# A change to a kernel

A Trainium2 kernel in raw Bass. Each change is traced through the code before it is run; then its result is given, and at the end why.

## The inputs

From the reference program:

~~~python
kernel_name = 'mk_adaln_d2_jaxref_r8_3ce3ea'
~~~

The reference program's inputs, by name, type and shape:

~~~text
L0_attn_x: float32 [16, 256, 128]
L0_attn_Wq: float32 [128, 128]
L0_attn_bq: float32 [128]
L0_attn_Wk: float32 [128, 128]
L0_attn_bk: float32 [128]
L0_attn_Wv: float32 [128, 128]
L0_attn_bv: float32 [128]
L0_attn_Wpos: float32 [128, 128]
L0_attn_Wout: float32 [128, 128]
L0_attn_bout: float32 [128]
L0_attn_u_bias: float32 [16, 8]
L0_attn_v_bias: float32 [16, 8]
L0_attn_ln_gamma: float32 [128]
L0_attn_ln_beta: float32 [128]
L0_ffn_router_w: float32 [8, 128]
L0_ffn_w_gate: float32 [8, 256, 128]
L0_ffn_w_up: float32 [8, 256, 128]
L0_ffn_w_down: float32 [8, 128, 256]
L0_c: float32 [16, 128]
L0_wmod: float32 [128, 768]
L1_attn_wq: float32 [128, 128]
L1_attn_bq: float32 [128]
L1_attn_wk: float32 [128, 128]
L1_attn_bk: float32 [128]
L1_attn_wv: float32 [128, 128]
L1_attn_bv: float32 [128]
L1_attn_wo: float32 [128, 128]
L1_attn_bo: float32 [128]
L1_ffn_w_gate: float32 [352, 128]
L1_ffn_w_up: float32 [352, 128]
L1_ffn_w_down: float32 [128, 352]
L1_c: float32 [16, 128]
L1_wmod: float32 [128, 768]
~~~

## The kernel

This version passes the check below. Parts that the changes do not touch are left out, as marked.

~~~python
import itertools
from contextlib import ExitStack
import numpy as np
import concourse.bass as bass
from concourse import mybir
F32 = mybir.dt.float32
F16 = mybir.dt.float16
I32 = mybir.dt.int32
ALU = mybir.AluOpType
ACT = mybir.ActivationFunctionType
AX_X = mybir.AxisListType.X
B, T, D = 16, 256, 128
H, DH = 16, 8
N = B * T
NT = N // 128
# ... lines 16 to 25 left out
BANKS = (0, 4, 1, 5, 2, 6, 3, 7)
# ... lines 27 to 54 left out
def adaln_program(nc, a, out):
# ... lines 56 to 69 left out
    with outer:
# ... lines 71 to 78 left out
        PS = outer.enter_context(nc.psum_tensor("PS", [128, 8, 512], F32))
# ... lines 80 to 144 left out
        HN2 = sb("HN2", [128, NT, D], F32, l1)
# ... lines 146 to 155 left out
        CT = [sb(f"CT{j}", [128, 512], F32, l1) for j in range(2)]
        l1.close()
        ff = ExitStack()
        HN3 = sb("HN3", [128, NT, D], F32, ff)
        XQ = sb("XQ", [128, NT, D], F32, ff)
        QS = [t.bitcast(F32) for t in (XX[:, 0:2 * N], XX[:, 2 * N:4 * N])]
        AM = [sb(f"AM{j}", [128, NT * 8], F32, ff) for j in range(3)]
        SGP = sb("SGP", [128, 2, FF], F32, ff)
        HQ = [sb(f"HQ{j}", [128, 2, FF], F32, ff) for j in range(2)]
        XT = [sb(f"XT{j}", [128, 2, 128], F32, ff) for j in range(2)]
        HT = [sb(f"HT{j}", [128, 2, 3, 128], F32, ff) for j in range(2)]
        YB = [sb(f"YB{j}", [128, 2, 128], F32, ff) for j in range(2)]
        pair_buffers = [[QS[j][:, 2 * FF * v:2 * FF * (v + 1)].rearrange("p (k s) -> p k s", s=16) for j in range(2)]
                        + [AM[j][:, 2 * FF // 16 * v:2 * FF // 16 * (v + 1)] for j in range(3)] for v in range(2)]
        gate_up = PS[:, 0:4, 0:FF].rearrange("p (u w) f -> p u w f", w=2)
        UNITS = [(2 * m, 2) for m in range(PAIRS - 1)] + [(NT - 2, 1), (NT - 1, 1)]
        U = len(UNITS)
        ff.close()
        ld_con, ld_pos, ld_w, ld_col = (sem(s) for s in ("ld_con", "ld_pos", "ld_w", "ld_col"))
        ld_x = [sem(f"ld_x{q}") for q in range(4)]
        ld_c = sem("ld_c")
        ld_mod = [sem(f"ld_mod{l}") for l in range(2)]
        dve, pool, act_s, pe_s = sem("dve_step"), sem("pool_step"), sem("act_step"), sem("pe_step")
        khi_first, k_first, khi_out, k_out, qvb_out, qv_out, qu_out, pos_out, ones_set, w_low, hb_done, hi_done, x_high, f_round, l_tr, l_ev, root_done, centred, scale_done, mod_ready, bias_done, o_mul, l_mul = (sem(s) for s in ("khi_first", "k_first", "khi_out", "k_out", "qvb_out", "qv_out", "qu_out", "pos_out", "ones_set", "w_low", "hb_done", "hi_done", "x_high", "f_round", "l_tr", "l_ev", "root_done", "centred", "scale_done", "mod_ready", "bias_done", "o_mul", "l_mul"))
        weights_ready, cmbt, acc_free, moe_added, loop_dve = (sem(s) for s in (
            "weights_ready", "cmbt", "acc_free", "moe_added", "loop_dve"))
        h_even, h_odd, gate_dve, norm_dve, lg_read = (sem(s) for s in ("h_even", "h_odd", "gate_dve", "norm_dve", "lg_read"))
        loop_per = [0]
        pre_ready, gap_ready, l_kkm, f_xt, f_q = (sem(s) for s in ("pre_ready", "gap_ready", "l_kkm", "f_xt", "f_q"))
        pe_prep, prep_done = sem("pe_prep"), sem("prep_done")
        h_ready, t_done, t_evac = sem("h_ready"), sem("t_done"), sem("t_evac")
        var_ready, rstd_ready = sem("var_ready"), sem("rstd_ready")
        proj, high_done, stage, v_mm, v_done = (sem(s) for s in ("proj", "high_done", "stage", "v_mm", "v_done"))
        zeroed = sem("zeroed")
        x_in = [sem(f"x_in{p}") for p in range(2)]
        y_in = [sem(f"y_in{p}") for p in range(2)]
        max_mm, max_done, neg_ready = (sem(s) for s in ("max_mm", "max_done", "neg_ready"))
        neg_in = [sem(f"neg_in{i}") for i in range(2)]
        st_mm, exp_done, pv_mm, ev_done = (sem(s) for s in ("st_mm", "exp_done", "pv_mm", "ev_done"))
        den_out, den_in, rec_ready, rec_out, rec_in, norm_done, num_out = (sem(s) for s in (
            "den_out", "den_in", "rec_ready", "rec_out", "rec_in", "norm_done", "num_out"))
        t_den_out, t_den_in, t_rec_out, t_rec_in, t_norm, t_num_out = (sem(s) for s in (
            "t_den_out", "t_den_in", "t_rec_out", "t_rec_in", "t_norm", "t_num_out"))
        o_in, o_mm, o_add = sem("o_in"), sem("o_mm"), sem("o_add")
        ld_moe, ld_l1, ld_ff = (sem(s) for s in ("ld_moe", "ld_l1", "ld_ff"))
        m_tr, m_ev, lg_mm, cmb = sem("m_tr"), sem("m_ev"), sem("lg_mm"), sem("cmb")
        gu_mm, sg_done, h_done, y_mm, acc_done = (sem(s) for s in ("gu_mm", "sg_done", "h_done", "y_mm", "acc_done"))
        l_q, l_ex, l_qd, l_kv, l_kvd, l_kk, l_kkd = (sem(s) for s in (
            "l_q", "l_ex", "l_qd", "l_kv", "l_kvd", "l_kk", "l_kkd"))
        l_nd, l_ndd, l_o, l_od = (sem(s) for s in ("l_nd", "l_ndd", "l_o", "l_od"))
        f_w, f_tr, f_ev, f_gu, f_sg, f_h, f_ht, f_hv, f_y, f_out = (sem(s) for s in (
            "f_w", "f_tr", "f_ev", "f_gu", "f_sg", "f_h", "f_ht", "f_hv", "f_y", "f_out"))
        f_ye, f_yg, x_round, f_xtr, f_wround = (sem(s) for s in ("f_ye", "f_yg", "x_round", "f_xtr", "f_wround"))
        stored = sem("stored")
        l_feat, stored_last = sem("l_feat"), sem("stored_last")
        block = outer.enter_context(nc.Block())
        x_tok = a["L0_attn_x"].rearrange("b (n l) d -> l b n d", l=IL)
        out_tok = out.rearrange("b (n l) d -> l b n d", l=IL)
        def projection(c):
            kind, chunk = (1, c) if c < 4 else (0, c - 4) if c < 12 else (1, c - 8) if c < 16 else (2, c - 16)
            return kind, chunk, banks[c % 6]
        def natural(c, part):
            kind, chunk, bank = projection(c)
            to = NAT[2 * kind + part][:, 512 * chunk:512 * chunk + 512]
            if kind == 1:
                return to.rearrange("p (i b) -> p i b", b=B), bank.rearrange("p (b i) -> p i b", b=B)
            return to, bank
# ... lines 223 to 229 stand in the diff
        X_FIRST, X_LOADS = (16 * (12 + 12 + 2), 16 * (8 + 8 + 2)), 16 * (8 + 8 + 2)
        Y_LOADS = 16 * (8 + 16 + 2)
        def key_row(b):
            return 8 * (4 * (b % 4) + b // 4)
        @block.sync
        def _(sp):
            sp.dma_start(CON[:, C_BD:], consts[:, C_BD:]).then_inc(ld_con, 16)
            for l in range(2):
                sp.dma_start(CTR[0:16, l, :], a[f"L{l}_c"]).then_inc(ld_c, 16)
            def quarter(q):
                for l in range(IL):
                    sp.dma_start(R2[B * l:B * (l + 1), 8 * q:8 * q + 8, :], x_tok[l][:, 8 * q:8 * q + 8]).then_inc(ld_x[q], 16)
            sp.dma_start(WMOD[0], a["L0_wmod"]).then_inc(ld_mod[0], 16)
            quarter(0)
            quarter(1)
            sp.dma_start(WMOD[1], a["L1_wmod"]).then_inc(ld_mod[1], 16)
            quarter(2)
            for i, w in enumerate(("Wq", "Wk", "Wv", "Wpos", "Wout")):
                sp.dma_start(WN[:, i, :], a["L0_attn_" + w]).then_inc(ld_w, 16)
            quarter(3)
            for i, v in enumerate(("bq", "bk", "u_bias", "v_bias", "ln_gamma", "ln_beta")):
                src = a["L0_attn_" + v]
                src = src.rearrange("(p o) -> p o", o=1) if len(src.shape) == 1 else \
                    src.rearrange("h (d o) -> (h d) o", o=1)
                sp.dma_start(COL[:, i:i + 1], src).then_inc(ld_col, 16)
            sp.dma_start(CON[:, :C_BD], consts[:, :C_BD]).then_inc(ld_pos, 16)
            for dst, v in ((BVR, "bv"), (BOUT, "bout")):
                sp.dma_start(dst[:, :], a["L0_attn_" + v].partition_broadcast(128)).then_inc(ld_col, 16)
            def positions(h):
                p = h % 2
                src = pos_d[h]
                window = bass.AP(src.tensor, src.offset, [[64, 4], [512, 3 * DH], [1, 319]])
                sp.dma_start(TB[p][0:96, 0:319], window).then_inc(x_in[p], 16)
            def maximum_positions(h):
                p = h % 2
                src = pos_d[h, 0]
                window = bass.AP(src.tensor, src.offset, [[32, 8], [512, DH], [1, 287]])
                sp.dma_start(TM[p][0:64, 0:287], window).then_inc(y_in[p], 16)
            def key_operands(h):
                sp.dma_start(KC[h % 2][0:96, :, :].rearrange("p c j -> p (c j)"),
                             k4_d[h].rearrange("w k d x -> (w k d) x")).then_inc(x_in[h % 2], 16)
            def maximum_keys(h):
                sp.dma_start(KM[h % 2][:, :], khi_d[DH * h:DH * h + DH, :].rearrange("d (n j) -> n d j", n=B))\
                    .then_inc(y_in[h % 2], 16)
            def maximum_queries(h, src):
                for s in range(8):
                    sp.dma_start(YP[h % 2][8 * (7 - s):8 * (7 - s) + 8, :].rearrange("p (b s a) -> p s b a", b=B, s=8)[:, s],
                                 src.rearrange("p (b s a) -> p s b a", b=B, s=8)[:, s]).then_inc(y_in[h % 2], 16)
            def first_position_queries(h):
                p, rows = h % 2, slice(DH * h, DH * h + DH)
                for j in range(4):
                    cols = slice(1024 * (3 - j), 1024 * (3 - j) + 1024)
                    for k, part in enumerate(PARTS):
                        to = 24 * j + 8 * k
                        sp.dma_start(XP[p][to:to + 8, cols], NAT[NAT_QV + part][rows, cols]).then_inc(x_in[p], 16)
            def first_content_queries(h):
                p, rows = h % 2, slice(DH * h, DH * h + DH)
                for w in range(4):
                    for k, part in enumerate(PARTS):
                        to = 24 * w + 8 * k
                        sp.dma_start(XC[p][to:to + 8, :].rearrange("p (c w i) -> p w c i", c=4, w=4)[:, w],
                                     NAT[NAT_QU + part][rows, :].rearrange("p (c w i) -> p w c i", c=4, w=4)[:, w]).then_inc(x_in[p], 16)
            def score_queries(h):
                p = h % 2
                both, high = qv_d[h].rearrange("k d x -> (k d) x"), qv_d[h, 0]
                for j in range(4):
                    cols = slice(1024 * (3 - j), 1024 * (3 - j) + 1024)
# ... lines 297 to 401 left out
        def _(gp):
# ... lines 403 to 571 left out
        def _(act):
# ... lines 573 to 582 left out
            def transposed_quarter(q):
                for c in (2 * q, 2 * q + 1):
                    act.wait_ge(t_done, c + 1)
                    A(BY_BATCH[:, :, 32 * c:32 * c + 32], banks[4 + c % 2].rearrange("p (i b) -> p b i", b=B), ACT.Identity,
                      bias=COL[:, 5:6], scale=COL[:, 4:5]).then_inc(t_evac, 1)
# ... lines 588 to 628 left out
            for h in range(H):
                for u in range(8):
                    jt, up = u // 4, u % 4
                    act.wait_ge(st_mm, 8 * h + u + 1)
                    if up == 0 and h:
                        act.wait_ge(pv_mm, 2 * h + jt - 1)
# ... lines 635 to 639 left out
                    A(P[jt][:, 1024 * up:1024 * up + 1024].rearrange("p (k x) -> p k x", k=2), ST[u % 2], ACT.Exp).then_inc(exp_done, 1)
# ... lines 641 to 659 left out
            for c in range(8):
                if c >= 2:
                    act.wait_ge(o_mm, c - 1)
                A(OB[c % 2].rearrange("p (q a b) -> p q a b", q=4, a=8), NUM[:, c % 2::2, c // 2], ACT.Copy).then_inc(o_in, 1)
            def centre_tiles(n, dst, tiles):
                act.wait_ge(rstd_ready, turn(n, tiles[0] // 8))
                for t in tiles:
                    last = A(dst[:, t, :], R2[:, t, :], ACT.Identity, bias=LN[:, 3, t:t + 1], scale=LN[:, 2, t:t + 1])
                    if t % 4 == 3:
                        last.then_inc(centred, 1)
            def expert_input(c):
                act.wait_ge(t_done, 8 + c + 1)
                A(XH[:, 0, 512 * c:512 * c + 512], banks[6 + c % 2], ACT.Copy).then_inc(t_evac, 1)
            def linear_input(c):
                act.wait_ge(t_done, 16 + c + 1)
                A(BY_BATCH[:, :, 32 * c:32 * c + 32], banks[6 + c % 2].rearrange("p (i b) -> p b i", b=B), ACT.Copy)\
                    .then_inc(t_evac, 1)
            def feed_weights(part):
                act.wait_ge(f_tr, part + 1)
                if part == 0:
                    A(WGU, PS[:, 6:8, 0:FF], ACT.Copy).then_inc(f_ev, 1)
                else:
                    A(WD1[:, 0:2, :], banks[6][:, 0:256].rearrange("p (c d) -> p c d", c=2), ACT.Copy)
                    A(WD1[0:96, 2, :], banks[6][0:96, 256:384], ACT.Copy).then_inc(f_ev, 1)
            def high_hidden(tc, k):
                act.wait_ge(hb_done, 16 * tc + k + 3)
                act.wait_ge(y_mm, 8 * tc + k // 2 + 1)
                A(HH[k % 4][:, 0, :], HB[k % 2][:, :], ACT.Copy).then_inc(hi_done, 1)
            def beside(tc, k):
                if tc == 0 and 4 <= k < 8:
                    centre_tiles(3, HN1, range(24 + 2 * (k - 4), 26 + 2 * (k - 4)))
                elif tc == 0 and k in (11, 12):
                    expert_input(k - 7)
                elif tc == 1 and k in (2, 3):
                    expert_input(k + 4)
                elif tc == 4 and k in (6, 10):
                    feed_weights(k // 4 - 1)
                elif tc in (3, 5, 7):
                    q = (tc - 3) // 2
                    if 1 <= k < 5:
                        centre_tiles(4, HN2, range(8 * q + 2 * (k - 1), 8 * q + 2 * k))
                    elif k in (13, 15):
                        linear_input(2 * q + (k - 13) // 2)
            centre_tiles(3, HN1, range(0, 8))
            centre_tiles(3, HN1, range(8, 16))
            expert_input(0)
            expert_input(1)
            centre_tiles(3, HN1, range(16, 24))
            expert_input(2)
            expert_input(3)
            for tc in range(8):
                for k in range(16):
                    act.wait_ge(gu_mm, 16 * tc + k + 1)
                    act.wait_ge(hb_done, 16 * tc + k + 1)
                    A(SG[k % 2][:, :], banks[k % 2][:, :], ACT.Silu, scale=1.0 / WS).then_inc(sg_done, 1)
                    if k:
                        high_hidden(tc, k - 1)
                    beside(tc, k)
                high_hidden(tc, 15)
            act.wait_ge(ld_l1, 128)
            def query_parts(c):
                n = feature("q", c)
                act.wait_ge(l_q, c + 1)
                if n >= 2:
                    act.wait_ge(l_feat, n - 1)
                A(EX[n % 2][:, :], banks[c % 2], ACT.Exp, bias=BQ1)
                A(RL[n % 2][:, :], banks[c % 2], ACT.Relu, bias=BQ1).then_inc(l_ex, 1)
# ... lines 727 to 750 stand in the diff
            def stationary(m):
                v, (t, n) = m % 2, UNITS[m]
                act.wait_ge(f_xtr, m + 1)
                if m >= 2:
                    act.wait_ge(f_gu, m - 1)
                A(XT[v][:, 0:n, :], banks[7][:, 0:128 * n].rearrange("p (u t) -> p u t", u=n), ACT.Copy).then_inc(f_xt, 1)
            def silu_gate(m):
                act.wait_ge(f_gu, m + 1)
                n = UNITS[m][1]
                A(SGP[:, 0:n, :], gate_up[:, 0:n, 0], ACT.Silu).then_inc(f_sg, 1)
            def evacuate_hidden(m):
                v = m % 2
                act.wait_ge(f_ht, m + 1)
                if m >= 2:
                    act.wait_ge(f_y, m - 1)
                n = UNITS[m][1]
                t = PS[:, 4:6, 0:384].rearrange("p u (c t) -> p u c t", c=3)
                A(HT[v][:, 0:n, 0:2, :], t[:, 0:n, 0:2], ACT.Copy)
                A(HT[v][0:96, 0:n, 2, :], t[0:96, 0:n, 2], ACT.Copy).then_inc(f_hv, 1)
            def evacuate_output(m):
                v = m % 2
                act.wait_ge(f_y, m + 1)
                if m >= 2:
                    act.wait_ge(f_out, m - 1)
                n = UNITS[m][1]
                A(YB[v][:, 0:n, :], banks[6][:, 0:128 * n].rearrange("p (u d) -> p u d", u=n), ACT.Copy).then_inc(f_ye, 1)
            for q in range(3):
                centre_tiles(5, HN3, range(8 * q, 8 * q + 8))
            stationary(0)
            stationary(1)
            centre_tiles(5, HN3, range(24, 32))
            A(ZR[:, 0:1], LN[:, 5, 0:1], ACT.Silu)
            silu_gate(0)
            stationary(2)
            for m in range(U + 2):
                if m + 1 < U:
                    silu_gate(m + 1)
                if m >= 2:
                    evacuate_output(m - 2)
                if 1 <= m <= U:
                    evacuate_hidden(m - 1)
                if m + 3 < U:
                    stationary(m + 3)
            act.wait_ge(f_out, U)
            for l in range(IL // 2, IL):
                act.dma_start(out_tok[l][:, NT - 1:, :], R2[B * l:B * (l + 1), NT - 1:, :]).then_inc(stored_last, 16)
            act.wait_ge(stored_last, 16 * IL // 2)
        @block.tensor
        def _(pe):
            mm, tr = nc.tensor.matmul, nc.tensor.transpose
            pe.wait_ge(ld_con, 16)
            pe.wait_ge(ld_c, 32)
            for l in range(2):
                last = tr(banks[l][:, 0:16], CTR[0:16, l, :], ident[0:16, 0:16])
            last.then_inc(pe_prep, 1)
            pe.wait_ge(prep_done, 1)
            for l in range(2):
                pe.wait_ge(ld_mod[l], 16)
                mm(banks[2 * l], CTR[:, l, :], WMOD[l][:, 0:512], start=True, stop=True)
                mm(banks[2 * l + 1][:, 0:256], CTR[:, l, :], WMOD[l][:, 512:768], start=True, stop=True).then_inc(pe_prep, 1)
            pe.wait_ge(ld_w, 80)
            for i in range(4):
                last = tr(banks[6][:, 128 * i:128 * i + 128], WN[:, i, :], ident)
            tr(banks[7][:, 0:128], WN[:, 4, :], ident).then_inc(pe_prep, 1)
            def transposes(c):
                pe.wait_ge(h_ready, c + 1)
                if c >= 2:
                    pe.wait_ge(t_evac, c - 1)
# ... lines 819 to 829 left out
            for q in range(4):
# ... lines 831 to 834 left out
                if q < 2:
                    pe.wait_ge(t_evac, 2 * q + 2)
# ... lines 837 to 840 left out
            pe.wait_ge(t_evac, 8)
# ... lines 842 to 844 left out
            for c in range(8):
                if c >= 2:
                    pe.wait_ge(v_done, c - 1)
                for j in range(4):
                    b, jt = 2 * c + j // 2, j % 2
                    last = mm(banks[6 + c % 2][:, 128 * j:128 * j + 128],
                              BY_BATCH[:, b, 128 * jt:128 * jt + 128], WVT[:, :], start=True, stop=True)
# ... lines 852 to 868 left out
            def scores(h, k):
                p, g = h % 2, 8 * h + k // 2
                jt, bank = k // 8, BANKS[k % 8]
# ... lines 872 to 881 left out
                for a in range(8):
                    y0 = 128 * jt - (8 * bank + a) + 63
# ... lines 884 to 886 left out
                for c in range(4):
                    last = mm(o[:, 128 * c:128 * c + 128].rearrange("p (b s a) -> p b s a", b=4, s=4),
                              KC[p][0:97, c, 128 * jt:128 * jt + 128], xc[0:97, bank, 4 * c:4 * c + 4],
# ... lines 890 to 892 left out
            def context_part(h, jt, half):
                if half == 0:
                    pe.wait_ge(exp_done, 8 * h + 4 * jt + 4)
                    if jt == 0 and h:
                        pe.wait_ge(ev_done, h)
                p = P[jt].rearrange("p (q b x) -> p b q x", q=8, b=B)
                for b in range(8 * half, 8 * half + 8):
                    c, g = b // 4, b % 4
                    v0 = ((b * 2 + jt) * H + h) * VW
                    last = mm(PV[32 * g:32 * g + 32, c, :].rearrange("p (q x) -> p q x", q=8), V[:, v0:v0 + 32], p[:, b],
                              start=(jt == 0 and c % 2 == 0), stop=(jt == 1), skip_group_check=True)
# ... lines 904 to 947 left out
            def linear_transposes(c):
# ... lines 949 to 951 left out
                elif c >= 2:
                    pe.wait_ge(t_evac, 16 + c - 1)
                if c == 2:
                    pe.wait_ge(f_ev, 2)
                for j in range(4):
                    last = tr(banks[6 + c % 2][:, 128 * j:128 * j + 128], HN2[:, 4 * c + j, :], ident)
                last.then_inc(t_done, 1)
            def feed_transposes(part):
                pe.wait_ge(f_w, part + 1)
                if part == 0:
                    pe.wait_ge(t_evac, 16 + 2)
# ... lines 963 to 968 left out
                    pe.wait_ge(f_ev, 1)
                    for c in range(3):
                        m = (128, 128, 96)[c]
                        last = tr(banks[6][0:m, 128 * c:128 * c + 128], FN[:, 768 + 128 * c:768 + 128 * c + m], ident)
                last.then_inc(f_tr, 1)
            def logits(half):
                pe.wait_ge(x_high, 4 * half + 4)
                for n in range(16):
                    cols = slice(2048 * half + 128 * n, 2048 * half + 128 * n + 128)
                    o = banks[4 + 2 * half][:, 2 * E * n:2 * E * n + 2 * E]
                    mm(o, XH[:, 0, cols], RT2[:, :, :], start=(n == 0), stop=False, skip_group_check=True)
                    last = mm(o[:, 0:E], XH[:, 1, cols], RT2[:, 0, :], start=False, stop=True, skip_group_check=True)
                last.then_inc(lg_mm, 1)
            def split_products(o, w, x, first=True, final=True):
                mm(o, w[0], x[0], start=first, stop=False)
                mm(o, w[0], x[1], start=False, stop=False)
                return mm(o, w[1], x[0], start=False, stop=final)
            def experts_up(tc, k):
                pe.wait_ge(hb_done, 16 * tc + k + 1)
                x = [XH[:, s, 512 * tc:512 * tc + 512] for s in range(2)]
                for w in range(2):
                    last = split_products(banks[2 * w + k % 2], [W2[w][:, s, k, :] for s in range(2)], x)
                last.then_inc(gu_mm, 1)
            def expert_down(tc, e):
                pe.wait_ge(h_even, 8 * tc + e + 1)
                pe.wait_ge(h_odd, 8 * tc + e + 1)
                pe.wait_ge(acc_done, 8 * tc + e + 1)
                for t in range(4):
                    for k in range(2):
                        last = split_products(banks[4 + e % 2][:, 128 * t:128 * t + 128],
                                              [HH[(2 * e + k) % 4][:, s, 128 * t:128 * t + 128] for s in range(2)],
                                              [W2[2][:, s, 2 * e + k, :] for s in range(2)], k == 0, k == 1)
                last.then_inc(y_mm, 1)
            def beside(tc, k):
                if tc == 0 and k in (10, 11):
                    expert_transposes(k - 6)
                elif tc == 1 and k == 1:
                    expert_transposes(6)
                    expert_transposes(7)
                elif tc == 1 and k == 8:
                    logits(1)
                elif tc == 4 and k in (2, 8):
                    feed_transposes(k // 8)
                elif tc in (3, 5, 7) and k in (12, 14):
                    linear_transposes(tc - 3 + (k - 12) // 2)
            pe.sem_inc(y_mm, 2)
            for c in range(4):
                expert_transposes(c)
            pe.wait_ge(w_low, 13)
            logits(0)
            for tc in range(8):
                for k in range(16):
                    experts_up(tc, k)
                    if k % 2 == 0:
                        if k >= 4:
                            if tc == 0 and k == 4:
                                pe.wait_ge(lg_read, 1)
                            expert_down(tc, k // 2 - 2)
                        elif tc:
                            expert_down(tc - 1, E - 2 + k // 2)
                    beside(tc, k)
            expert_down(7, E - 2)
            expert_down(7, E - 1)
            pe.wait_ge(ld_l1, 128)
            q_bi = QT[:, :].rearrange("p (b i) -> p b i", b=B)
            def queries(c):
                pe.wait_ge(t_evac, 16 + c + 1)
                if c >= 2:
# ... lines 1037 to 1045 stand in the diff
                last.then_inc(l_kv, 1)
            def key_products(b):
                pe.wait_ge(l_feat, feature("k", 8 + b // 2) + 1)
                if b >= 2:
                    pe.wait_ge(l_kkd, 2 * (b - 1))
                if b == 0:
                    pe.wait_ge(pool, E + 1)
                for jt in range(2):
# ... lines 1054 to 1069 stand in the diff
                if i < 6:
# ... lines 1071 to 1076 stand in the diff
                    pe.wait_ge(l_ev, c - 1)
# ... lines 1078 to 1084 stand in the diff
                    pe.wait_ge(l_ndd, c - 1)
                for j in range(4):
                    b, jt = 2 * c + j // 2, j % 2
                    last = mm(banks[2 * (c % 2) + j // 2][:, ND * jt:ND * jt + ND],
                              q_bi[:, b, 128 * jt:128 * jt + 128], KVM[:, b, :], start=True, stop=True)
                last.then_inc(l_nd, 1)
                if c:
                    turn_attention(c - 1)
            turn_attention(7)
            pe.wait_ge(l_ev, 8)
            for c in range(8):
                if c >= 2:
                    pe.wait_ge(l_mul, c - 1)
                for j in range(4):
                    n = 4 * c + j
                    last = mm(banks[4 + c % 2][:, 128 * j:128 * j + 128], R1[:, 128 * n:128 * n + 128], L1W[:, 3, :],
                              start=True, stop=True)
                last.then_inc(l_o, 1)
            def input_transposes(m):
                t, n = UNITS[m]
                pe.wait_ge(h_ready, 24 + 2 * (t // 8) + 2)
                if m:
                    pe.wait_ge(f_xt, m)
                for u in range(n):
                    last = tr(banks[7][:, 128 * u:128 * u + 128], XQ[:, t + u, :], ident)
                last.then_inc(f_xtr, 1)
            def gate_and_up(m):
                pe.wait_ge(f_xt, m + 1)
                if m:
                    pe.wait_ge(f_h, m)
                for u in range(UNITS[m][1]):
                    for w in range(2):
                        last = mm(banks[2 * u + w][:, 0:FF], XT[m % 2][:, u, :], WGU[:, w, :], start=True, stop=True)
                last.then_inc(f_gu, 1)
            def hidden_transposes(m):
                pe.wait_ge(f_q, m + 1)
                if m:
                    pe.wait_ge(f_hv, m)
                for u in range(UNITS[m][1]):
                    for c in range(3):
                        k = (128, 128, 96)[c]
                        last = tr(banks[4 + u][0:k, 128 * c:128 * c + 128], HQ[m % 2][:, u, 128 * c:128 * c + k], ident)
                last.then_inc(f_ht, 1)
            def down(m):
                pe.wait_ge(f_hv, m + 1)
                if m:
                    pe.wait_ge(f_ye, m)
                for u in range(UNITS[m][1]):
                    for c in range(3):
                        k = (128, 128, 96)[c]
                        last = mm(banks[6][:, 128 * u:128 * u + 128], HT[m % 2][0:k, u, c, :], WD1[0:k, c, :], start=(c == 0), stop=(c == 2))
                last.then_inc(f_y, 1)
            pe.wait_ge(l_mul, 8)
            input_transposes(0)
            input_transposes(1)
            gate_and_up(0)
            input_transposes(2)
            for m in range(U + 2):
                if m + 1 < U:
                    gate_and_up(m + 1)
                if m >= 2:
                    down(m - 2)
                if 1 <= m <= U:
                    hidden_transposes(m - 1)
                if m + 3 < U:
                    input_transposes(m + 3)
        @block.vector
        def _(ve):
# ... lines 1153 to 1381 left out
            def expert_low(c):
                cols = slice(512 * c, 512 * c + 512)
                ve.wait_ge(t_evac, 8 + c + 1)
# ... lines 1385 to 1446 left out
            def linear_norm(q):
                return quarter_modulated(2, q, HN2, MOD[1][:, 1, :], MOD[1][:, 0, :])
            for c in range(4):
                attention_gate(c)
            for _ in quarter_statistics(0, o_add, 2):
                pass
            for c in range(4, 8):
                attention_gate(c)
            for _ in quarter_statistics(1, o_add, 4):
                pass
            for _ in quarter_statistics(2, o_add, 6):
                pass
            for _ in expert_norm(0):
                pass
            for _ in quarter_statistics(3, o_add, 8):
                pass
            for _ in expert_norm(1):
                pass
# ... lines 1465 to 1469 left out
            next_norm = [linear_norm(q) for q in range(4)]
            def beside(tc, k):
                if tc == 0:
                    if k < 4:
                        for _ in range(3 if k < 3 else 2):
                            next(first_gating)
                    if k in (4, 5):
                        for _ in range(9 - k):
# ... lines 1478 to 1491 left out
                    next(second_gating)
                if tc in (2, 4, 6) and k >= 10:
                    next(next_statistics[tc // 2 - 1])
                elif tc in (3, 5, 7) and 6 <= k < 10:
                    next(next_norm[(tc - 3) // 2])
            def weigh(tc, e, first=False):
                ve.wait_ge(y_mm, 8 * tc + e + 3)
                if e:
                    ve.wait_ge(acc_done, 8 * tc + e + 2)
                else:
                    ve.wait_ge(cmbt, tc + 1)
                    if not first:
                        ve.wait_ge(acc_free, tc)
                for t in range(4):
                    y = banks[4 + e % 2][:, 128 * t:128 * t + 128]
                    c = CMBT[:, t, e:e + 1]
                    last = TS(ACC[:, t, :], y, c, None, ALU.mult) if e == 0 else \
                        STT(ACC[:, t, :], y, c, ACC[:, t, :], ALU.mult, ALU.add)
                last.then_inc(acc_done, 1)
            def hidden_product(tc, k):
                ve.wait_ge(sg_done, 16 * tc + k + 1)
                if tc or k >= 2:
                    ve.wait_ge(*((h_odd, 8 * tc + k // 2) if k % 2 else (h_even, 8 * tc + k // 2)))
                STT(HB[k % 2][:, :], banks[2 + k % 2], 1.0 / WS, SG[k % 2][:, :], ALU.mult, ALU.mult).then_inc(hb_done, 1)
            def low_hidden(tc, k):
                ve.wait_ge(hi_done, 16 * tc + k + 1)
                TT(HH[k % 4][:, 1, :], HB[k % 2][:, :], HH[k % 4][:, 0, :], ALU.subtract).then_inc(h_even, 1)
            for tc in range(8):
                for e in range(E):
                    for k in (2 * e, 2 * e + 1):
                        hidden_product(tc, k)
                        if k % 2:
                            low_hidden(tc, k - 1)
                        beside(tc, k)
                    if e == 0 and tc:
                        weigh(tc - 1, E - 2)
                    elif e == 1 and tc:
                        weigh(tc - 1, E - 1)
                    elif e == 3 and tc == 0:
                        weigh(tc, 0, True)
                        weigh(tc, 1)
                    elif e > 1 and (tc or e > 3):
                        weigh(tc, e - 2)
            weigh(7, E - 2)
            weigh(7, E - 1)
            ve.wait_ge(ld_l1, 128)
            def feature_map(dst, e, r, done):
                STT(dst, e, 1.0, r, ALU.min, ALU.add).then_inc(done, 1)
            def query_features(c):
                n = feature("q", c)
                ve.wait_ge(l_ex, n + 1)
                e, r = (t[n % 2][:, :].rearrange("p (b i) -> p b i", b=B) for t in (EX, RL))
                feature_map(QT[:, :].rearrange("p (b i) -> p b i", b=B)[:, :, 32 * c:32 * c + 32], e, r, l_feat)
            def keys_values(u):
                ve.wait_ge(l_kv, u + 1)
                kv = banks[2 + u % 2].rearrange("p (t s d) -> p t s d", t=2, s=2)
                b, jt = slice(2 * (u % 8), 2 * (u % 8) + 2), u // 8
                for s, dst in enumerate((KN[:, b, jt, :], VN[:, b, jt, 0:128])):
                    TT(dst, kv[:, :, s, :], BKV[:, 128 * s:128 * s + 128].unsqueeze(1).to_broadcast([128, 2, 128]),
                       ALU.add).then_inc(l_kvd, 1)
            def key_features(u):
                n = feature("k", u)
                ve.wait_ge(l_ex, n + 1)
                e, r = (t[n % 2][:, 0:256].rearrange("p (t d) -> p t d", t=2) for t in (EX, RL))
                feature_map(KN[:, 2 * (u % 8):2 * (u % 8) + 2, u // 8, :], e, r, l_feat)
            def masked_products(b):
                ve.wait_ge(l_kkm, b + 1)
                TT(KVM[:, b, 0:D], banks[4 + b % 2][:, 0:128], blockdiag, ALU.mult).then_inc(l_kkd, 1)
# ... lines 1560 to 1576 stand in the diff
                    keys_values(9 + i)
                key_features(8 + i)
                if i:
                    masked_products(2 * i - 2)
# ... lines 1581 to 1586 stand in the diff
                z = ZR[:, 0:64].rearrange("p (b j h) -> p b j h", b=2, j=2)
                if c:
                    ve.wait_ge(l_ndd, c)
                if c >= 2:
                    ve.wait_ge(l_tr, c - 1)
                step(TS(z, nd[:, :, :, D:], 1e-6, None, ALU.add))
                step(nc.vector.reciprocal(z, z))
                TT(CT[c % 2][:, :].rearrange("p (b j h e) -> p b j h e", b=2, j=2, e=DH),
                   nd[:, :, :, 0:D].rearrange("p b j (h e) -> p b j h e", e=DH),
                   z.unsqueeze(4).to_broadcast([128, 2, 2, H, DH]), ALU.mult).then_inc(l_ndd, 1)
            def linear_gate(c):
                ve.wait_ge(l_o, c + 1)
                gate_projection(c, banks[4 + c % 2], MOD[1][:, 2, :], CT[c % 2][:, :], l_mul, l_od)
            w = HN3[:, :, :].rearrange("p n (k s) -> p (n k) s", s=16)
            BLOCKS = NT * D // 16 // 4
            def feed_statistics(q):
                return quarter_statistics(q, l_od, 2 * q + 2)
            def feed_norm(q):
                return quarter_modulated(3, q, HN3, MOD[1][:, 4, :], MOD[1][:, 3, :], pre_ready)
            def feed_input(q):
                k = slice(BLOCKS * q, BLOCKS * (q + 1))
                t = [QS[j][:, :].rearrange("p (k s) -> p k s", s=16)[:, k] for j in range(2)]
                ve.wait_ge(pre_ready, 2 * q + 2)
                yield from quantised(w[:, k], t[0], t[1], [AM[j][:, k] for j in range(3)], norm, x_round)
            hidden_step = Later(ve, loop_dve)
            def hidden(m):
                v, n = m % 2, UNITS[m][1]
                ve.wait_ge(f_sg, m + 1)
                if m >= 2:
                    ve.wait_ge(f_ht, m - 1)
                elif m == 1:
                    ve.wait_ge(h_ready, 24 + 4)
                TT(HQ[v][:, 0:n, :], SGP[:, 0:n, :], gate_up[:, 0:n, 1], ALU.mult).then_inc(f_h, 1)
                yield
                ve.wait_ge(f_h, m + 1)
                buffers = [t[:, 0:n * FF // 16] for t in pair_buffers[v]]
                yield from quantised(HQ[v][:, 0:n, :].rearrange("p u (k s) -> p (u k) s", s=16), *buffers[0:2], buffers[2:],
                                     hidden_step, f_round)
            for c in range(4):
                linear_gate(c)
            for _ in feed_statistics(0):
                pass
            for c in range(4, 6):
                linear_gate(c)
            for _ in feed_statistics(1):
                pass
            for c in range(6, 8):
                linear_gate(c)
            for piece in (feed_norm(0), feed_statistics(2), feed_input(0), feed_norm(1), feed_statistics(3), feed_input(1)):
                for _ in piece:
                    pass
            behind = itertools.chain(feed_norm(2), feed_input(2), feed_norm(3), feed_input(3))
            for m in range(U):
                for _ in hidden(m):
                    next(behind, None)
_OUTS = [((B, T, D), "float32")]
def kernel(**inputs):
    import numpy as _np
    import concourse.bacc as _bacc
    from concourse import mybir as _mybir
    from concourse.bass_utils import run_bass_kernel_spmd as _run
    nc = _bacc.Bacc("TRN2", target_bir_lowering=False, num_devices=1)
    arrays, aps = {}, {}
    for name in inputs:
        x = _np.ascontiguousarray(inputs[name])
        arrays[f"in_{name}"] = x
        aps[name] = nc.dram_tensor(f"in_{name}", x.shape, _mybir.dt.from_np(x.dtype), kind="ExternalInput").ap()
    shape, dtype = _OUTS[0]
# ... lines 1655 to 1658 left out
~~~

## The check

Each version is built for the chip and then run in the instruction-level simulator with its race detector on. The run must end, and the outputs must be finite and agree with the reference within bounds. A version can fail by a data race, a semaphore race, a deadlock, NaN or inf, wrong values, a read of memory that it has not written, or a refusal by the build. The simulator fills memory that was never written with NaN and refuses most reads of bytes that still belong to an earlier tile.

## Change 1, to the kernel above

~~~diff
--- before.py
+++ after.py
@@ -223,7 +223,7 @@
         NORMS = ((1, 0), (1, 1), (1, 2), (2, 0), (1, 3), (2, 1), (2, 2), (2, 3))
         def turn(norm, q):
             return NORMS.index((norm, q)) + 1 if norm < 3 else 8 + 4 * (norm - 3) + q + 1
-        FEATURES = [("q", c) for c in range(6)] + [("k", u) for u in range(8)] + [("q", 6), ("q", 7)] + [("k", u) for u in range(8, 16)]
+        FEATURES = [("k", u) for u in range(8)] + [("q", c) for c in range(6)] + [("k", u) for u in range(8, 16)] + [("q", 6), ("q", 7)]
         def feature(kind, n):
             return FEATURES.index((kind, n))
         PARTS = (0, 1, 0)
@@ -727,24 +727,25 @@
             def key_parts(u):
                 n, k = feature("k", u), KN[:, 2 * (u % 8):2 * (u % 8) + 2, u // 8, :]
                 act.wait_ge(l_kvd, 2 * u + 1)
-                act.wait_ge(l_feat, n - 1)
+                if n >= 2:
+                    act.wait_ge(l_feat, n - 1)
                 A(EX[n % 2][:, 0:256].rearrange("p (t d) -> p t d", t=2), k, ACT.Exp)
                 A(RL[n % 2][:, 0:256].rearrange("p (t d) -> p t d", t=2), k, ACT.Relu).then_inc(l_ex, 1)
-            for c in range(4):
-                query_parts(c)
-            centre_tiles(4, HN2, range(24, 32))
-            for c in range(4, 6):
-                query_parts(c)
             for u in range(4):
                 key_parts(u)
+            centre_tiles(4, HN2, range(24, 32))
+            for u in range(4, 8):
+                key_parts(u)
+            for c in range(2):
+                query_parts(c)
             linear_input(6)
             linear_input(7)
-            for u in range(4, 8):
+            for c in range(2, 6):
+                query_parts(c)
+            for u in range(8, 16):
                 key_parts(u)
             for c in range(6, 8):
                 query_parts(c)
-            for u in range(8, 16):
-                key_parts(u)
             for c in range(8):
                 act.wait_ge(l_tr, c + 1)
                 A(R1_bi[:, 2 * c:2 * c + 2, :], banks[6 + c % 2].rearrange("p (b i) -> p b i", b=2), ACT.Copy).then_inc(l_ev, 1)
@@ -1037,9 +1038,10 @@
                     pe.wait_ge(l_ex, feature("q", c - 2) + 1)
                 mm(banks[c % 2], L1W[:, 0, :], BY_BATCH[:, :, 32 * c:32 * c + 32], start=True, stop=True).then_inc(l_q, 1)
             def keys_values(u):
+                jt = u // 8
+                pe.wait_ge(t_evac, 16 + 4 * jt + 4)
                 if u >= 2:
                     pe.wait_ge(l_kvd, 2 * (u - 2) + 2)
-                jt = u // 8
                 for t in range(2):
                     last = mm(banks[2 + u % 2][:, 256 * t:256 * t + 256], BY_BATCH[:, 2 * (u % 8) + t, 128 * jt:128 * jt + 128],
                               L1W[:, 1:3, :], start=True, stop=True)
@@ -1054,16 +1056,14 @@
                     last = mm(banks[4 + b % 2][:, 0:129], KN[:, b, jt, :], VN[:, b, jt, 0:129],
                               start=(jt == 0), stop=(jt == 1))
                 last.then_inc(l_kkm, 1)
-            for c in range(6):
-                queries(c)
-            for u in range(4):
+            for u in range(8):
                 keys_values(u)
+            queries(0)
+            queries(1)
             linear_transposes(6)
             linear_transposes(7)
-            for u in range(4, 8):
-                keys_values(u)
-            queries(6)
-            queries(7)
+            for c in range(2, 6):
+                queries(c)
             keys_values(8)
             keys_values(9)
             for i in range(8):
@@ -1071,6 +1071,8 @@
                     keys_values(10 + i)
                 key_products(2 * i)
                 key_products(2 * i + 1)
+            queries(6)
+            queries(7)
             def turn_attention(c):
                 pe.wait_ge(l_ndd, c + 1)
                 if c >= 2:
@@ -1078,7 +1080,7 @@
                 for j in range(4):
                     last = tr(banks[6 + c % 2][:, 128 * j:128 * j + 128], CT[c % 2][:, 128 * j:128 * j + 128], ident)
                 last.then_inc(l_tr, 1)
-            pe.wait_ge(l_kvd, 32)
+            pe.wait_ge(l_feat, len(FEATURES))
             for c in range(8):
                 pe.wait_ge(l_kkd, 2 * (2 * c + 2))
                 if c >= 2:
@@ -1560,17 +1562,15 @@
                 TS(KVM[:, b, D:], blockdiag[:, 0:D:DH], banks[4 + b % 2][:, 128:129], None, ALU.mult).then_inc(l_kkd, 1)
             for _ in next_statistics[3]:
                 pass
-            for c in range(6):
-                query_features(c)
-            for _ in next_norm[3]:
-                pass
             keys_values(0)
             for u in range(8):
                 if u < 7:
                     keys_values(u + 1)
                 key_features(u)
-            query_features(6)
-            query_features(7)
+            for _ in next_norm[3]:
+                pass
+            for c in range(6):
+                query_features(c)
             keys_values(8)
             for i in range(8):
                 if i < 7:
@@ -1581,6 +1581,8 @@
                     masked_products(2 * i - 1)
             masked_products(14)
             masked_products(15)
+            query_features(6)
+            query_features(7)
             for c in range(8):
                 ve.wait_ge(l_nd, c + 1)
                 nd = PS[:, 2 * (c % 2):2 * (c % 2) + 2, 0:2 * ND].rearrange("p b (j e) -> p b j e", j=2)
~~~

### Trace

1. The hunks in order.
   - `FEATURES` is reordered: k0–k7 are n=0..7, q0–q5 are 8..13, k8–k15 are 14..21, and q6, q7 are 22, 23.
   - ACT: `key_parts` guards its `l_feat` wait with `n >= 2`. The call order becomes k0–3, `centre_tiles` 24..31, k4–7, q0–1, `linear_input(6)`, `linear_input(7)`, q2–5, k8–15, q6–7.
   - PE: `keys_values` gains `pe.wait_ge(t_evac, 16 + 4 * jt + 4)`. The order becomes kv0–7, q0–1, transposes 6–7, q2–5, kv8–9, product loop, q6–7.
   - PE: before the numerators, `l_kvd` 32 becomes `l_feat` 24.
   - DVE: k0–7, then `next_norm[3]`, q0–5, k8–15 with the masked products, q6–7.
   - Touched: `EX`, `RL`, `KN`, `VN`, `QT`, `BY_BATCH`, banks 0–7.

2. Is `BY_BATCH` complete where `keys_values` now reads it first? For jt=0 the read is columns 0..127. `linear_input(c)` writes columns 32c..32c+31 and brings `t_evac` to 16+c+1, so c=0..3 gives 20, exactly the new wait. Inputs 0..5 are issued on ACT inside tc 3, 5, 7, ahead of this phase. For jt=1 the wait is 24, which is input 7. Inputs 6 and 7 write columns 192..255, disjoint from the jt=0 reads. Weights come under `pe.wait_ge(ld_l1, 128)`.

3. Banks at entry. kv0 and kv1 write banks 2 and 3, last read by `hidden_product` on DVE. `expert_down(7, E - 1)` waited for `h_even` and `h_odd` at 64. The printed `h_even` increment follows both of its tc's hidden products in DVE order up to k=15, since `low_hidden(7, 14)` is issued after `hidden_product(7, 15)`. Bank 3 is therefore free. Banks 0 and 1 were read by Silu, and those hidden products waited on `sg_done`, so queries 0 and 1 are safe.

4. `EX` and `RL` have two slots. Now n=0 and n=1 are keys and need no wait. k2 (n=2) waits `l_feat` 1, meaning feature 0 has consumed slot 0. q0 (n=8) waits 7, freeing slot 0 from n=6. k8 (n=14) waits 13, freeing n=12. q7 (n=23) waits 22, freeing n=21. DVE emits features in the order k0–7, q0–5, k8–15, q6–7, the same as `FEATURES`, so every count names the intended slot. ACT follows that order too, so `l_ex` n+1 is also right.

5. Does removing the early `l_feat` wait expose `KN`? `key_parts(u)` waits `l_kvd` 2u+1. Each `keys_values` increments twice, KN first, so the count names KN of u. `key_features(u)` overwrites `KN` only after `l_ex` n+1, from the Relu after the Exp. Both ACT reads precede it; ACT is a strict FIFO.

6. First use of KN, VN, EX and RL memory. The first ACT write to `EX` now follows `l_kvd` 1, which follows `l_kv` 1, which PE issues after the last expert matmul. That is at least as late as the former `l_q` 1. `KN` is written by DVE after `next_statistics[3]`, still in front. The allocations of these buffers and the Pool code are omitted; no conclusion is drawn from them beyond this.

7. Deadlock, first part. PE issues kv0–7, each u≥2 waiting `l_kvd` 2u-2, which DVE delivers in pairs. DVE needs kv(u+1) before feature u; ACT supplies k0–3, then `centre_tiles` waits `rstd_ready` 16. That comes from `next_statistics[3]`, already run on DVE. k4–7 follow, then DVE enters `next_norm[3]`, with all centring issued earlier on ACT.
   ACT meanwhile does q0 (`l_feat` 7) and q1 (`l_feat` 8), both available before `next_norm[3]`. It then blocks on `t_done` 23, which PE supplies after queries 0, 1 and the HN2 norm. No DVE step in that norm needs a query, so no cycle forms.

8. Middle part. PE queries(2) waits `l_ex` 9, which is q0, already issued by ACT. q2 on ACT needs `l_feat` 9, supplied by `query_features(0)` after the norm. queries(5) waits `t_evac` 22. kv8 waits 24 and `l_kvd` 14; kv9 waits 16. All earlier suppliers are free to run.

9. Product loop. At i=0, kv10 waits `l_kvd` 18, supplied by DVE `keys_values(8)`. `key_products(0)` waits `l_feat` 15, which is k8. At i=1, kv11 waits 20 from DVE kv9, and product 2 waits `l_kkd` 2 from `masked_products(0)`, issued after k9. That feature needs `l_ex` 16, from ACT k9 with `l_kvd` 19 and `l_feat` 14. At i=6 and 7 PE has no kv left, and DVE consumes kv15 at i=6. Product 15 waits `l_feat` 22 and `l_kkd` 28. The loop ends.

10. Tail. PE queries(6) waits `l_ex` 13 (q4), freeing bank 0; queries(7) waits 14, freeing bank 1. ACT q6 waits `l_feat` 21, which is k14. DVE issues `masked_products(14)` and `masked_products(15)`, then features 22 and 23. PE waits on 24, and nothing later on PE is needed for that count.

11. Is dropping `l_kvd` 32 safe? The numerators at c=0 write banks 0 and 1, last read by ACT q6 and q7. `l_feat` 24 follows `l_ex` 24, so those reads are over. Without it banks 0 and 1 would race, so the new wait is the essential one. At c=1 banks 2 and 3 were read by DVE kv14 and kv15. Both are issued before the last `l_feat` increments, and the Trainium skill's PSUM page has the VectorE queue strict FIFO. The 24th increment also follows several later DVE waits, among them `masked_products(15)`, whose PE product consumed VN of u=15. So the bank reads are finished. QT is wholly written at 24 as well.

12. Banks 4 and 5 for the products: `pe.wait_ge(pool, E + 1)` remains, and the products start behind `l_feat` 15, after the `weigh` reads on DVE. Banks 6 and 7 for transposes 6 and 7: the `t_evac` 16+c-1 wait remains. `masked_products` still gates KVM through `l_kkd` 2*(2c+2).

13. Every product operand: `KN` jt=0 features are n≤7, well below 15, and jt=1 uses `feature("k", 8 + b // 2) + 1`, recomputed from the new list. No literal tied to the old list appears in the printed lines. The `next_norm[3]` generator emits its steps where it is consumed. The wait lines of its omitted helper cannot be checked, though the relative order of centring and norms is the same.

14. Weighing. No cycle, stale slot or bank overlap was found. The riskiest access is the first numerator write to banks 0 and 1 just after the late queries 6 and 7, closed by `pe.wait_ge(l_feat, len(FEATURES))`. The remaining doubt is in omitted Pool code and allocation aliasing. The forecast is that the version passes.

Verdict before the run: it passes the check (chance of passing: 88 in 100).

### Result

The version passed the check. It also gave the right result on a Trainium2 chip.

## Why change 1 passed

A near version failed with a data race:

~~~text
PsumBankConflict: PSUM bank conflict (core 0): Activation READ(PS) and the earlier PE WRITE(PS) both use PSUM bank 0, partitions 0-31, and nothing orders them: the earlier instruction is PE instruction #7304 and engine Activation is only synchronized with PE instructions through #7301.
Prior Instruction I-11856 :  PE Matmult out=[dt.float32@PS_set+144:[[4096, 128], [1, 144]]] in=[dt.float32@KVM_set:[[2304, 128], [1, 144]], dt.float32@QT_set+128:[[4096, 128], [1, 128]]] start_tensor_calc=True stop_tensor_calc=True tile_size=(128, 128) tile_position=(0, 0) 
[cut]
~~~

From that version to this one:

~~~diff
--- before.py
+++ after.py
@@ -1081,5 +1081,5 @@
                     last = tr(banks[6 + c % 2][:, 128 * j:128 * j + 128], CT[c % 2][:, 128 * j:128 * j + 128], ident)
                 last.then_inc(l_tr, 1)
-            pe.wait_ge(l_kvd, 32)
+            pe.wait_ge(l_feat, len(FEATURES))
             for c in range(8):
                 pe.wait_ge(l_kkd, 2 * (2 * c + 2))
~~~

The riskiest place is the move of `queries(6)` and `queries(7)` behind the product loop. They write banks 0 and 1, `query_parts(6)` and `query_parts(7)` read those banks on ACT, and the very next PE matmuls, the numerators at c=0, write the same two banks.

`pe.wait_ge(l_feat, len(FEATURES))` keeps this right. `q6` and `q7` are entries 22 and 23, so count 24 means DVE has consumed both. DVE waited for `l_ex` 24, which ACT raises after its last bank read. The count also says that `QT` is complete.

The near version had `pe.wait_ge(l_kvd, 32)` there. That count only says that the sixteen key and value pairs are evacuated, and `l_kkd` 4 at c=0 only covers masked products 0 and 1. Neither orders ACT's reads. Its message names a PE write to `PS_set+144` in bank 0 from `KVM_set` and `QT_set+128`: the numerator of b=0, jt=1. The Activation read is likely `query_parts(6)`, ordered with PE only through #7301, while the write is #7304.

The rule is in the PSUM page and the message: two engines on one bank and quadrant must be ordered. The near version on a chip: not run.

The trace in hindsight. The forecast was right. Step 11 decided it: it said that without the new wait "banks 0 and 1 would race", which the near version's message shows for bank 0. Recounted: 24 features, q6 at 22, q7 at 23; `rstd_ready` 16; `t_done` 23; `l_feat` 15 for product 0 and 22 for product 15; `l_kkd` 28 there. Step 6 left the omitted allocations and Pool code open, and steps 7 and 13 rested in part on the left-out norm helper. The result settles those doubts: the check passed and the chip gave the right result.

To carry over. When work that uses a PSUM bank is moved later on PE, check that the wait before the bank's next writer counts the moved work's reader on the other engine, not just the event that used to come last.
